# A change to a kernel

A Trainium2 kernel in raw Bass for eight cores. Each change is traced through the code before it is run; then its result is given, and at the end why.

## The inputs

From the reference program:

~~~python
kernel_name = 'mk_seq_preln_d1_jaxref_2048_523892'
def setup_inputs(seed: int = 0):
    np.random.seed(seed)
    _w = jnp.asarray
    def _L0_attn_setup():
        import jax, jax.numpy as jnp
        import numpy as np
        DIM = 2048
        N_HEAD = 16
        HEAD_DIM = DIM // N_HEAD
        key = jax.random.key(seed)
        k1, k2, k3 = jax.random.split(key, 3)
        B, N = (8, 4096)
        x = jax.random.normal(k1, (B, N, DIM), dtype=jnp.float32)
        w_qkv = jax.random.normal(k2, (3 * DIM, DIM), dtype=jnp.float32) * DIM ** (-0.5)
        w_proj = jax.random.normal(k3, (DIM, DIM), dtype=jnp.float32) * DIM ** (-0.5)
        return {'x': x, 'w_qkv': w_qkv, 'w_proj': w_proj}
    _L0_attn_in = _L0_attn_setup()
    def _L0_ffn_setup():
        import jax, jax.numpy as jnp
        import numpy as np
        LHS_BITS = 8
        RHS_BITS = 8
        def fake_quant(x, bits, axes):
            qmax = 2.0 ** (bits - 1) - 1.0
            amax = jnp.max(jnp.abs(x), axis=axes, keepdims=True)
            scale = jnp.where(amax > 0, amax / qmax, jnp.ones_like(amax))
            q = jnp.clip(jnp.round(x / scale), -qmax, qmax) * scale
            return x + jax.lax.stop_gradient(q - x)
        key = jax.random.key(seed)
        k1, k2, k3 = jax.random.split(key, 3)
        B, S, D, F = (4, 2048, 2048, 2048)
        x = jax.random.normal(k1, (B, S, D), dtype=jnp.float32)
        kernel = jax.random.normal(k2, (D, F), dtype=jnp.float32) * (1.0 / np.sqrt(D))
        bias = jax.random.normal(k3, (F,), dtype=jnp.float32) * 0.02
        return {'x': x, 'kernel': kernel, 'bias': bias}
    _L0_ffn_in = _L0_ffn_setup()
    _d = {
        "L0_attn_x": _L0_attn_in["x"],
        "L0_attn_w_qkv": _L0_attn_in["w_qkv"],
        "L0_attn_w_proj": _L0_attn_in["w_proj"],
        "L0_ffn_kernel": _L0_ffn_in["kernel"],
        "L0_ffn_bias": _L0_ffn_in["bias"],
    }
    _x0 = _d["L0_attn_x"]
    _d["L0_attn_x"] = jax.random.normal(jax.random.fold_in(jax.random.key(seed), 1), (1, 8192, 2048), dtype=_x0.dtype)
    del _x0
    return _d
~~~

## The kernel

This version passes the check below. Parts that the changes do not touch are left out, as marked.

~~~python
import numpy as np
import ml_dtypes
import concourse.bass as bass
import concourse.mybir as mybir
from concourse.bass_utils import run_bass_kernel_spmd
BF = ml_dtypes.bfloat16
F32 = mybir.dt.float32
BF16 = mybir.dt.bfloat16
F16 = mybir.dt.float16
I16 = mybir.dt.int16
I8 = mybir.dt.int8
AF = mybir.ActivationFunctionType
ALU = mybir.AluOpType
AX = mybir.AxisListType
NL, D, H, HD, E = 1024, 2048, 16, 128, 6144
NT, NC, NE, NG = 8, 16, 48, 32
SCALE = float(HD) ** -0.5
EPS = 1e-5
GUARD = 1e-30
Q = 1.0 / 127.0
MAGIC = 12582912.0
NW, NX = 6, 4
HEADE, SE0, NP = 4, 6, 18
TAILE = NE - SE0 - 2 * NP
VT = 6
JOBS = ([(e, 0) for e in range(HEADE)] + [(e, 1) for e in range(HEADE)]
        + [(e, h) for e in range(HEADE, SE0) for h in range(2)]
        + [(e, 0) for e in range(NE - TAILE, NE)]
        + [(e, 1) for e in range(NE - TAILE, NE)])
NJ = len(JOBS)
JIDX = {jb: j for j, jb in enumerate(JOBS)}
NH = 2 * SE0
NQ = NJ - TAILE
P0 = TAILE
Y0 = P0 + 32
NS = Y0 + 32
YORD = ([(k, u) for u in range(4) for k in range(2)]
        + [(k, u) for k in range(2, NT) for u in range(4)])
YIDX = {ku: y for y, ku in enumerate(YORD)}
L0, LP = P0 + 5, 6
LASTF = ((0, 2), (2, 3), (3, 4))
LASTC = ((1536, 1792), (1792, 2048), (0, 512), (512, 1024), (1024, 1536))
SLOTB = (0, 1, 5)
def _qbank(j):
    if j >= NQ:
        return SLOTB[(j - NQ) % 3]
    if j >= NH:
        return (j - NH) % 3
    return {8: 5, 9: 1, 10: 3, 11: 2}.get(j, j % 5)
QBANK = [_qbank(j) for j in range(NJ)]
QPREV = [max([i for i in range(j) if QBANK[i] == QBANK[j]], default=None)
         for j in range(NJ)]
def wslot(e):
    if e < NW:
        return e
    if e < NW + NX:
        return e
    return (e - NW - NX) % NW
def wcount(e):
    return 16 * (1 + sum(wslot(i) == wslot(e) for i in range(e)))
PSTEPS = [(0, 0), (5, 1), (9, 2), (15, 3), (19, 4)]
PANEL = {(29 * i + a) // 4: (i, k) for i in range(NC // 2) for a, k in PSTEPS}
SETS = ((0, 1, 2), (4, 3, 5))
ORDER = (1, 5, 6, 2, 7, 3, 4)
def prod(p, m):
    return 7 * p + ORDER.index(m) + 1
def build_program():
    nc = bass.Bass("TRN2", target_bir_lowering=False,
                   dynamic_dma_scratch_size=8192)
    d_xatt = nc.dram_tensor("x_att", [NL, D], F32, kind="ExternalInput").ap()
    d_xres = nc.dram_tensor("x_res", [NL, D], F32, kind="ExternalInput").ap()
    d_wqkv = nc.dram_tensor("wqkv", [128 * NE, D], F32, kind="ExternalInput").ap()
    d_wp = nc.dram_tensor("wp", [512, 8192], F32, kind="ExternalInput").ap()
    d_wk = nc.dram_tensor("wk", [D, D], F32, kind="ExternalInput").ap()
    d_bias = nc.dram_tensor("bias", [1, D], F32, kind="ExternalInput").ap()
    d_ident = nc.dram_tensor("ident", [128, 128], F16, kind="ExternalInput").ap()
    d_idb = nc.dram_tensor("idb", [128, 128], BF16, kind="ExternalInput").ap()
    d_neg = nc.dram_tensor("neg", [128, 128], BF16, kind="ExternalInput").ap()
    d_out = nc.dram_tensor("out", [NL, D], F32, kind="ExternalOutput").ap()
    d_kq = nc.dram_tensor("kq_spill", [512, 8192], I8).ap()
    d_ks = nc.dram_tensor("ks_spill", [1, D], F32).ap()
    d_bq = nc.dram_tensor("bq_spill", [1, D], F32).ap()
    BASE = 8448
    def A(name, shape, dt, offset):
        return nc.alloc_sbuf_tensor_at(name, shape, dt, offset=BASE + offset)
# ... lines 86 to 91 left out
    wqb = [A(f"wqb{i}", [128, 2048], BF16,
             offset=180224 + 4096 * i if i < NW else 98304 + 4096 * (i - NW))
           for i in range(NW + NX)]
    tA = {m: A(f"tA{m}", [128, 4096], F16, offset=o)
          for m, o in ((1, 131072), (2, 139264), (4, 147456))}
    wS = [A(f"wS{m}", [128, 1024], BF16, offset=155648 + 2048 * m)
          for m in range(4)]
    part2 = A("part2", [128, 512], F32, offset=208896)
# ... lines 100 to 139 left out
    def cc(i, n=1):
        return cols[:, i:i + n]
    C_BN = [0, 24]
    C_BN2 = [48, 72]
    C_MV = [96 + 2 * t for t in range(8)]
    C_RS = [112 + t for t in range(8)]
    C_NB = [120 + t for t in range(8)]
    C_KA, C_KS, C_KR = 128, 129, 130
    C_NM = [164, 168]
    C_DEN = [180, 184]
    C_RD = [188, 192]
    C_MV2 = [196 + 2 * t for t in range(8)]
    C_NMU = [212 + t for t in range(8)]
    C_RS2 = [220 + t for t in range(8)]
    C_AM = [228 + t for t in range(8)]
    C_SC = [287 + t for t in range(8)]
    C_RR = [244 + t for t in range(8)]
    C_SX = [252 + t for t in range(8)]
    C_YM = [260, 262]
    C_SY = [268 + t for t in range(8)]
    C_RY = [276 + t for t in range(8)]
    C_EPS = 284
    C_NHALF = 285
    pF = [nc.alloc_psum_tensor(f"pF{i}", [128, 512], F32) for i in range(6)]
    pH = [nc.alloc_psum_tensor(f"pH{i}", [128, 1024], F16) for i in range(2)]
# ... lines 165 to 168 left out
    def S_(name):
        if name not in sems:
            sems[name] = nc.semaphore(name).__enter__()
            cnt[name] = 0
        return sems[name]
    def inc(instr, name, k=1):
        h = S_(name)
        instr.then_inc(h, k)
        cnt[name] += k
        return (name, cnt[name])
    def wt(eng, handle):
        eng.wait_ge(S_(handle[0]), handle[1])
    def xr_half(b, h):
        c0 = 8192 * h + 1024 * b
        return xr[:, c0:c0 + 1024]
    def xr_quarter(b, u):
        c0 = 8192 * (u // 2) + 1024 * b + 512 * (u % 2)
        return xr[:, c0:c0 + 512]
    def xr_cols(b, c0, c1):
        o = 8192 * (c0 // 1024) + 1024 * b + c0 % 1024
        return xr[:, o:o + c1 - c0]
    def xr_tile(b):
        return xr.rearrange("p (h b c) -> p b h c", h=2, b=8)[:, b, :, :]
    def y_int(k):
        return yI[:, 2048 * k:2048 * (k + 1)]
    def halves(tile):
        return tile.rearrange("p (h c) -> p h c", h=2)
    def qkv_dst(e, h):
        T = (qT, kT, vT)[e // 16]
        return T.rearrange("p (x i t) -> p i x t", x=512, i=16, t=2)[
            :, e % 16, 256 * h:256 * h + 256, :]
    def qkv_src(j):
        return pF[QBANK[j]][:, :].rearrange("p (x t) -> p x t", x=256, t=2)
    def at_dst(t, hb):
        n0 = 128 * (t % 4)
        return aT.rearrange("p (h c n) -> p h c n", h=2, c=NC)[
            :, t // 4, 8 * hb:8 * hb + 8, n0:n0 + 128]
    def piece_dst(t, i):
        n0 = 128 * (t % 4) + 32 * i
        return aT.rearrange("p (h c n) -> p h c n", h=2, c=NC)[:, 1, :, n0:n0 + 32]
    def piece_cols(t):
        c0 = 96 + 32 * (t - VT)
        m2 = hst[:, c0:c0 + 8].rearrange("p (i k) -> p i k", i=4)
        return c0, m2, hst[:, c0 + 8:c0 + 12], hst[:, c0 + 12:c0 + 16]
    def pair_cols(p):
        return SE0 + 2 * p, SE0 + 2 * p + 1
    def pair_scale(p):
        return SCALE if SE0 + 2 * p < 16 else 1.0
    def bank_src(i):
        return pF[i][:, :].rearrange("p (x t) -> p x t", x=256, t=2)
    def part_src(p):
        return part[p % 2].rearrange("p (x t) -> p x t", x=256, t=2)
    def w_half(p, i, h):
        return wqb[wslot(pair_cols(p)[i])][:, 1024 * h:1024 * (h + 1)]
    def wait_pair_loaded(eng, p):
        for e in pair_cols(p):
            eng.wait_ge(S_(f"wL{wslot(e)}"), wcount(e))
    def wait_job_evac(eng, j):
        if j % 2 == 0:
            eng.wait_ge(S_("qEvV"), j // 2 + 1)
        else:
            eng.wait_ge(S_("qEvS"), j // 2 + 1)
    with nc.Block() as blk:
# ... lines 232 to 258 left out
                    kqr[ft % 2][:, :]), f"kSp{ft % 2}", 16)
                if ft % 2 == 1:
                    inc(sync.dma_start(d_ks[:, 128 * (ft - 1):128 * (ft + 1)],
                                       kRow[0:1, 0:256]), "kRs", 16)
            inc(sync.dma_start(neg[:, :], d_neg[:, :]), "cN", 16)
            def out_store(k):
                sync.wait_ge(S_("yR"), k + 1)
                if k == NT - 2:
                    sync.wait_ge(S_("yRg"), 1)
                inc(sync.dma_start(
                    d_out[128 * k:128 * (k + 1), :].rearrange(
                        "p (h c) -> p h c", h=2), xr_tile(k)), "oS", 16)
            sync.wait_ge(S_("tO"), NG)
            sync.wait_ge(S_("bSt"), 16)
            inc(sync.dma_start(bqb[:, :], d_bq.partition_broadcast(128)),
                "bqL", 16)
            sync.wait_ge(S_("kRs"), 8 * NC)
            inc(sync.dma_start(ksb[:, :], d_ks.partition_broadcast(128)),
                "ksL", 16)
            for k in range(NT - 1):
                out_store(k)
            k = NT - 1
            for i, (c0, c1) in enumerate(LASTC):
                sync.wait_ge(S_("yRq"), i + 1)
                inc(sync.dma_start(
                    d_out[128 * k:128 * (k + 1), c0:c1],
                    xr_cols(k, c0, c1)), "oS", 16)
            sync.wait_ge(S_("oS"), 16 * (NT + 4))
        @blk.gpsimd
        def _(g):
            def wq_load(e):
                inc(g.dma_start(wqb[wslot(e)][:, :],
                                d_wqkv[128 * e:128 * (e + 1), :]),
                    f"wL{wslot(e)}", 16)
            def wp_load(u, i):
                inc(g.dma_start(wpq[u][:, 2048 * i:2048 * (i + 1)],
                                d_wp[128 * u:128 * (u + 1),
                                     2048 * i:2048 * (i + 1)]),
                    f"wpL{u}", 16)
            def rstd(t):
                g.wait_ge(S_("aVar"), t + 1)
                h = inc(g.tensor_tensor(cc(C_RS[t]), cc(C_MV[t] + 1), cc(C_NHALF),
                                        ALU.pow), "aRs")
                if t < 4:
                    wt(g, h)
                    g.wait_ge(S_("aMu"), t + 1)
                    inc(g.tensor_tensor(cc(C_NB[t]), cc(C_NB[t]), cc(C_RS[t]),
                                        ALU.mult), "aRs")
            def rstd4(t):
                g.wait_ge(S_("aVar"), t + 1)
                _, m2, rs, nb = piece_cols(t)
                h = inc(g.tensor_tensor(rs, m2[:, :, 1],
                                        cc(C_NHALF).broadcast_to([128, 4]),
                                        ALU.pow), "aRs4")
                wt(g, h)
                inc(g.tensor_tensor(nb, m2[:, :, 0], rs, ALU.mult), "aRs4")
            def kq_load(u):
                if u == 0:
                    g.wait_ge(S_("kSp0"), 128)
                    g.wait_ge(S_("kSp1"), 128)
                    g.wait_ge(S_("qMM"), NJ)
                else:
                    g.wait_ge(S_("pMM"), 28 + u)
                inc(g.dma_start(kq[u][:, :], d_kq[128 * u:128 * (u + 1), :],
                                max_dma_last_dim=2048), f"kqL{u}", 16)
            g.wait_ge(S_("vNh"), 1)
            rstd(0)
            for e in range(NW):
                if e < 5:
                    g.wait_ge(S_(f"xL{e + 1}"), 16)
                wq_load(e)
                if e < 5:
                    rstd(e + 1)
                if e == 5:
                    rstd4(6)
                    rstd4(7)
            for e in range(NW, NW + NX):
                wq_load(e)
            for e in range(2):
                g.wait_ge(S_("qMM"), JIDX[(e, 1)] + 1)
                wq_load(e + NW + NX)
            for e in range(2, NW):
                g.wait_ge(S_("qMM"), JIDX[(e, 1)] + 1)
                wq_load(e + NW + NX)
            for p in range(2, NP):
                e = NW + NX + NW + 2 * (p - 2)
                if e < NE:
                    g.wait_ge(S_("sMM"), prod(p, 4))
                    wq_load(e)
                    wq_load(e + 1)
            g.wait_ge(S_("sMM"), prod(NP - 1, 5))
            wp_load(0, 0)
            wp_load(0, 1)
            g.wait_ge(S_("sMM"), prod(NP - 1, 6))
            wp_load(0, 2)
            wp_load(0, 3)
            g.wait_ge(S_("sMM"), prod(NP - 1, 4))
            for i in range(4):
                wp_load(1, i)
            g.wait_ge(S_("kQ"), NC - 1)
            wp_load(2, 0)
            wp_load(2, 1)
            g.wait_ge(S_("kQ"), NC)
            wp_load(2, 2)
            wp_load(2, 3)
            def norm(n):
                g.wait_ge(S_("vRc"), n + 1)
                e3 = Ebuf[n % 2].rearrange("p (j n) -> p j n", j=4)
                rb = cc(C_RD[n % 2], 4).unsqueeze(2).broadcast_to([128, 4, 128])
                inc(g.tensor_tensor(e3, e3, rb, ALU.mult), "gNm")
            for n in range(NG):
                norm(n)
                if n < 4:
                    g.wait_ge(S_("qMM"), JIDX[(NE - TAILE + n, 1)] + 1)
                    wp_load(3, n)
                if n == 16:
                    kq_load(0)
            for u in range(1, 4):
                kq_load(u)
            g.wait_ge(S_("bqL"), 16)
            for y in range(4 * (NT - 1)):
                k, u = YORD[y]
                cs = slice(512 * u, 512 * (u + 1))
                g.wait_ge(S_("yEv"), y + 1)
                inc(g.tensor_tensor(tt[k % 3][:, cs], tt[k % 3][:, cs], bqb[:, cs],
                                    ALU.add), "yB")
            k = NT - 2
            g.wait_ge(S_("yZ"), k + 1)
            h1 = xr_half(k, 1)
            h = inc(g.tensor_scalar(tt[k % 3][:, 1024:2048], y_int(k)[:, 1024:2048],
                                    cc(C_SY[k]), None, ALU.mult), "gS")
            wt(g, h)
            inc(g.tensor_tensor(h1, h1, tt[k % 3][:, 1024:2048], ALU.add), "yRg")
        @blk.scalar
        def _(s):
            def norm(t):
                s.wait_ge(S_("aRs"), 2 * t + 2)
                inc(s.activation(abuf[t % 4][:, :], xbuf[t][:, :], AF.Identity,
                                 bias=cc(C_NB[t]), scale=cc(C_RS[t])), "aN")
            def norm4(t):
                s.wait_ge(S_("aRs4"), 2 * (t - VT) + 2)
                s.wait_ge(S_("aT"), 2 * (t - 3))
                _, _, rs, nb = piece_cols(t)
                for i in range(4):
                    cs = slice(512 * i, 512 * (i + 1))
                    inc(s.activation(abuf[t % 4][:, cs], xbuf[t][:, cs], AF.Identity,
                                     bias=nb[:, i:i + 1], scale=rs[:, i:i + 1]), "aN4")
            def at_evac(t):
                s.wait_ge(S_("aT"), 2 * t + 2)
                src = pH[1][:, :].rearrange("p (c n) -> p c n", c=8)
                inc(s.copy(at_dst(t, 1), src), "aEvS")
            def q_evac(j):
                e, h = JOBS[j]
                s.wait_ge(S_("qMM"), j + 1)
                if e < 16:
                    inc(s.activation(qkv_dst(e, h), qkv_src(j), AF.Copy,
                                     scale=SCALE), "qEvS" if j % 2 else "qEvV")
                else:
                    inc(s.copy(qkv_dst(e, h), qkv_src(j)), "qEvS")
            def u_seed(p):
                b1, b2, _ = SETS[p % 2]
                s.wait_ge(S_("sMM"), prod(p, 1))
                if p >= 2:
                    s.wait_ge(S_("sC12"), p - 1)
                else:
                    wait_job_evac(s, (9, 10)[p])
                inc(s.copy(pF[b2][:, :], pF[b1][:, :]), "sU1")
            def m5_part(p):
                s.wait_ge(S_("sMM"), prod(p, 5))
                inc(s.activation(part[p % 2][:, :], pB[p % 2], AF.Copy,
                                 scale=pair_scale(p)), "sP5")
            def u2_seed(p):
                _, b2, b3 = SETS[p % 2]
                s.wait_ge(S_("sMM"), prod(p, 6))
                if p < 2:
                    wait_job_evac(s, (11, 8)[p])
                inc(s.copy(pF[b3][:, :], pF[b2][:, :]), "sU2")
            def c11(p):
                e1, _ = pair_cols(p)
                if e1 == 16:
                    s.wait_ge(S_("bSt"), 16)
                s.wait_ge(S_("sMM"), prod(p, 2))
                inc(s.activation(qkv_dst(e1, 0), bank_src(SETS[p % 2][0]), AF.Copy,
                                 scale=pair_scale(p)), "sC11")
            def u3_part(p):
                s.wait_ge(S_("sMM"), prod(p, 7))
                if p >= 1:
                    s.wait_ge(S_("sC22"), p)
                inc(s.activation(part2[:, :], pF[SETS[p % 2][2]][:, :], AF.Copy,
                                 scale=pair_scale(p)), "sU3")
            def c21(p):
                _, e2 = pair_cols(p)
                s.wait_ge(S_("sMM"), prod(p, 4))
                inc(s.activation(qkv_dst(e2, 0), bank_src(SETS[p % 2][2]), AF.Copy,
                                 scale=pair_scale(p)), "sC21")
            def exps(g):
                s.wait_ge(S_("vMx"), g + 1)
                if g >= 2:
                    s.wait_ge(S_("vTr"), g - 1)
                for j in range(4):
                    cs = slice(128 * j, 128 * (j + 1))
                    i = s.activation(Ebuf[g % 2][:, cs], pF[3 + g % 2][:, cs],
                                     AF.Exp, bias=cc(C_NM[g % 2] + j),
                                     accum_out=cc(C_DEN[g % 2] + j))
                inc(i, "sEx")
            def mask(g):
                if g == 0:
                    s.wait_ge(S_("cN"), 16)
                    s.wait_ge(S_("sC12"), NP)
                if g >= 2:
                    s.wait_ge(S_("sEx"), g - 1)
                inc(s.copy(pF[3 + g % 2].rearrange("p (j n) -> p j n", j=4),
                           neg[:, :].unsqueeze(1).broadcast_to([128, 4, 128])), "sMk")
            def xres_load(b):
                s.wait_ge(S_("tS"), 4 * b + 4)
                s.wait_ge(S_("vP"), 2 * b + 2)
                inc(s.dma_start(
                    xr_tile(b), d_xres[128 * b:128 * (b + 1), :].rearrange(
                        "p (h c) -> p h c", h=2)), f"xrL{b}", 16)
            def st_evac(g):
                s.wait_ge(S_("tO"), g + 1)
                inc(s.copy(sT[:, 512 * g:512 * (g + 1)], pF[2][:, :]), "sSt")
            def lt_evac(n):
                s.wait_ge(S_("lT"), n + 1)
                inc(s.copy(xqT[:, 1024 * n:1024 * (n + 1)], pL), "lE")
            def l_center(b, h):
                cs = slice(1024 * h, 1024 * (h + 1))
                if h == 0:
                    s.wait_ge(S_("lMu"), b + 1)
                    if b >= 1:
                        s.wait_ge(S_("lQ"), 2 * b)
                inc(s.activation(zb[:, cs], xr_half(b, h), AF.Identity,
                                 bias=cc(C_NMU[b])), "lC")
            def l_rstd(b):
                h = inc(s.activation(cc(C_RS2[b]), cc(C_MV2[b] + 1), AF.Ln,
                                     bias=cc(C_EPS)), "sS")
                wt(s, h)
                inc(s.activation(cc(C_RS2[b]), cc(C_RS2[b]), AF.Exp,
                                 scale=-0.5), "lRs")
            def l_round(b, h):
                cs = slice(1024 * h, 1024 * (h + 1))
                if h == 0:
                    s.wait_ge(S_("lR"), b + 1)
                inc(s.activation(zb[:, cs], zb[:, cs], AF.Copy,
                                 bias=MAGIC, scale=cc(C_RR[b])), "lZ")
            def y_round(k):
                s.wait_ge(S_("yS"), k + 1)
                inc(s.activation(y_int(k), tt[k % 3][:, :], AF.Relu,
                                 scale=cc(C_RY[k])), "yZ")
# ... lines 508 to 523 left out
            for j in range(5, NH, 2):
                q_evac(j)
            for p in range(NP):
                u_seed(p)
                m5_part(p)
# ... lines 529 to 536 left out
            for sl in range(NS + 2):
                if 1 <= sl <= TAILE and (NQ + sl - 1) % 2 == 1:
                    q_evac(NQ + sl - 1)
                b, r = (sl - L0) // LP, (sl - L0) % LP
# ... lines 541 to 547 left out
                b2, r2 = (sl - L0 - 7) // LP, (sl - L0 - 7) % LP
                if 0 <= b2 < NT and r2 in (0, 2):
                    lt_evac(2 * b2 + r2 // 2)
                if 2 <= sl < NG + 2:
                    st_evac(sl - 2)
                if sl < NG and sl % 4 == 3:
                    xres_load(sl // 4)
                if sl + 2 < NG:
                    mask(sl + 2)
                if 0 <= b < NT and r == 0:
                    l_rstd(b)
                r = sl - Y0 - 5
                if r in (3, 4):
                    y_round(r - 3)
                if r >= 8 and r % 4 == 0 and r // 4 < NT - 1:
                    y_round(r // 4)
            k = NT - 1
# ... lines 565 to 570 left out
        def _(v):
            def stats(t):
# ... lines 573 to 580 left out
                wt(v, h)
                inc(v.tensor_scalar(cc(C_MV[t] + 1), cc(C_MV[t] + 1), EPS, None,
                                    ALU.add), "aVar")
                if t < 4:
                    inc(v.tensor_scalar(cc(C_NB[t]), cc(C_MV[t]), -1.0, None,
                                        ALU.mult), "aMu")
            def norm(t):
                v.wait_ge(S_("aRs"), t + 5)
                v.wait_ge(S_("aT"), 2 * (t - 3))
                inc(v.tensor_scalar(abuf[t % 4][:, :], xbuf[t][:, :], cc(C_MV[t]),
                                    cc(C_RS[t]), ALU.subtract, ALU.mult), "aN")
            def stats4(t):
                v.wait_ge(S_(f"xL{t}"), 16)
# ... lines 594 to 610 left out
                wt(v, h)
                h0 = inc(v.tensor_scalar(m2[0:32, :, 0], m2[0:32, :, 0], -1.0, None,
                                         ALU.mult), "vS")
                h1 = inc(v.tensor_scalar(m2[0:32, :, 1], m2[0:32, :, 1], EPS, None,
                                         ALU.add), "vS")
                wt(v, h0)
# ... lines 617 to 621 left out
            def x_transp(t):
                for i in range(4):
                    v.wait_ge(S_("aN4"), 4 * (t - VT) + i + 1)
                    inc(v.transpose(piece_dst(t, i),
                                    abuf[t % 4][:, 512 * i:512 * (i + 1)]), "aTd")
            def at_evac(t, both=False):
                v.wait_ge(S_("aT"), 2 * t + 1)
                src = pH[0][:, :].rearrange("p (c n) -> p c n", c=8)
                inc(v.tensor_copy(at_dst(t, 0), src), "aEvV")
                if both:
                    v.wait_ge(S_("aT"), 2 * t + 2)
                    src = pH[1][:, :].rearrange("p (c n) -> p c n", c=8)
                    inc(v.tensor_copy(at_dst(t, 1), src), "aEvS")
            def q_evac(j):
                e, h = JOBS[j]
                v.wait_ge(S_("qMM"), j + 1)
                if e < 16:
                    inc(v.tensor_scalar(qkv_dst(e, h), qkv_src(j), SCALE, None,
                                        ALU.mult), "qEvV")
                else:
                    inc(v.tensor_copy(qkv_dst(e, h), qkv_src(j)), "qEvV")
            def scale_of(amax, sc, rc, name):
                h = inc(v.tensor_scalar(sc, amax, Q, GUARD, ALU.mult, ALU.max),
                        "vS")
                wt(v, h)
                return inc(v.reciprocal(rc, sc), name)
            def bias_max():
                v.wait_ge(S_("bL"), 16)
                h = inc(v.reduce_max(cc(C_KA), bia[:, :], AX.X,
                                     apply_absolute_value=True), "vS")
                wt(v, h)
                return scale_of(cc(C_KA), cc(C_KS), cc(C_KR), "vS")
            def bias_round(h):
                wt(v, h)
                return inc(v.tensor_scalar(bia[:, :], bia[:, :],
                                           cc(C_KR), MAGIC, ALU.mult, ALU.add),
                           "vS")
            def bias_back(h):
                wt(v, h)
                inc(v.tensor_scalar(bia[:, :], bia[:, :], MAGIC,
                                    cc(C_KS), ALU.subtract, ALU.mult), "bQ")
            def k_max(ft):
                v.wait_ge(S_(f"kL{ft % 2}"), 16 * (ft // 2 + 1))
                c0 = 128 * (ft % 2)
                w3 = wkf[ft % 2].rearrange("p (c n) -> p n c", c=NC)
                return inc(v.reduce_max(kM[:, c0:c0 + 128], w3, AX.X,
                                        apply_absolute_value=True), "vS")
# ... lines 669 to 693 left out
                                          kSm[0:32, 40:56]), "vS")
                wt(v, h)
                h = inc(v.tensor_copy(
                    kE.rearrange("p (j n) -> p j n", j=16),
                    kSm[:, 40:56].unsqueeze(2).broadcast_to([128, 16, 32])),
                    "vS")
                wt(v, h)
                if i >= 1:
                    v.wait_ge(S_("kRs"), 16 * i)
                return inc(v.transpose(kRow[:, :], kE[:, :]), "vS")
            def k_quant(ft, h):
                wt(v, h)
                if ft >= 2:
                    v.wait_ge(S_(f"kSp{ft % 2}"), 16 * (ft // 2))
                c0 = 256 + 128 * (ft % 2)
                rb = kRow[:, c0:c0 + 128].unsqueeze(1).broadcast_to([128, NC, 128])
                inc(v.tensor_tensor(kqr[ft % 2].rearrange("p (c n) -> p c n", c=NC),
                                    wkf[ft % 2].rearrange("p (c n) -> p c n", c=NC),
                                    rb, ALU.mult), "kQ")
            kh = {}
            def panel(spot):
                if spot not in PANEL:
                    return
                i, k = PANEL[spot]
                if k < 2:
                    kh[k] = k_max(2 * i + k)
                elif k == 2:
                    kh[2] = k_scale(i, kh[0], kh[1])
                else:
                    k_quant(2 * i + k - 3, kh[2])
            def x_sum(m):
                a11, a21, a12, a22 = (aT[:, 4096 * i:4096 * (i + 1)]
                                      for i in range(4))
                if m == 2:
                    v.wait_ge(S_("vSx"), 1)
                elif m == 4:
                    v.wait_ge(S_("vSx"), 2)
                elif m == 3:
                    v.wait_ge(S_("qMM"), NH)
                    v.wait_ge(S_("vSx"), 3)
                out, i0, i1 = {
                    1: (tA[1][:, :], a12, a11),
                    2: (tA[2][:, :], a22, tA[1][:, :]),
                    4: (tA[4][:, :], a21, tA[2][:, :]),
                    3: (a12, a22, a12)}[m]
                inc(v.tensor_tensor(out, i0, i1, ALU.subtract), "vSx")
            def x_back():
                a12, a22 = (aT[:, 4096 * i:4096 * (i + 1)] for i in (2, 3))
                v.wait_ge(S_("sMM"), prod(NP - 1, 7))
                inc(v.tensor_tensor(a12, a22, a12, ALU.subtract), "vXb")
            def w_sum(p, m):
                a11, a12 = w_half(p, 0, 0), w_half(p, 0, 1)
                a21, a22 = w_half(p, 1, 0), w_half(p, 1, 1)
                if m == 0:
                    wait_pair_loaded(v, p)
                elif m == 1:
                    v.wait_ge(S_("wS"), 4 * p + 1)
                elif m == 3:
                    v.wait_ge(S_("wS"), 4 * p + 2)
                if p >= 1:
                    v.wait_ge(S_("sMM"), prod(p - 1, (5, 6, 7, 3)[m]))
                i0, i1, op = ((a21, a22, ALU.add),
                              (wS[0][:, :], a11, ALU.subtract),
                              (a11, a21, ALU.subtract),
                              (a12, wS[1][:, :], ALU.subtract))[m]
                inc(v.tensor_tensor(wS[m][:, :], i0, i1, op), "wS")
            def c22(p):
                e1, e2 = pair_cols(p)
                if e1 == 16:
                    v.wait_ge(S_("bSt"), 16)
                v.wait_ge(S_("sMM"), prod(p, 5))
                v.wait_ge(S_("sU3"), p + 1)
                inc(v.scalar_tensor_tensor(
                    qkv_dst(e2, 1), pB[p % 2].rearrange(
                        "p (x t) -> p x t", x=256, t=2), pair_scale(p),
                    part2.rearrange("p (x t) -> p x t", x=256, t=2),
                    ALU.mult, ALU.add), "sC22")
            def c12(p):
                e1, _ = pair_cols(p)
                v.wait_ge(S_("sMM"), prod(p, 3))
                v.wait_ge(S_("sP5"), p + 1)
                inc(v.scalar_tensor_tensor(
                    qkv_dst(e1, 1), bank_src(SETS[p % 2][1]), pair_scale(p),
                    part_src(p), ALU.mult, ALU.add), "sC12")
            def row_max(g):
                v.wait_ge(S_("tS"), g + 1)
                inc(v.tensor_reduce(
                    cc(C_NM[g % 2], 4),
                    pF[3 + g % 2].rearrange("p (j n) -> p j n", j=4), AX.X,
                    ALU.max, negate=True), "vMx")
            def a_recip(g):
                v.wait_ge(S_("sEx"), g + 1)
                if g >= 2:
                    v.wait_ge(S_("gNm"), g - 1)
                inc(v.reciprocal(cc(C_RD[g % 2], 4), cc(C_DEN[g % 2], 4)),
                    "vRc")
            def a_transp(g):
                v.wait_ge(S_("gNm"), g + 1)
                if g == 0:
                    v.wait_ge(S_("kRs"), 8 * NC)
                if g >= 2:
                    v.wait_ge(S_("tO"), g - 1)
                inc(v.transpose(aTT[g % 2][:, :], Ebuf[g % 2][:, :]), "vTr")
            def v8_evac(m):
                v.wait_ge(S_("vP"), m + 1)
                if m >= 4:
                    v.wait_ge(S_("tO"), 2 * m - 6)
                inc(v.tensor_copy(
                    V8[(m // 2) % 2][:, 1024 * (m % 2):1024 * (m % 2) + 1024],
                    pV), "vE")
            def p_evac(b, u):
                v.wait_ge(S_("pMM"), 4 * b + u + 1)
                if u == 0:
                    v.wait_ge(S_(f"xrL{b}"), 16)
                xq4 = xr_quarter(b, u)
                h = inc(v.tensor_tensor(xq4, pF[SLOTB[(P0 + 4 * b + u) % 3]][:, :], xq4,
                                        ALU.add), "pEv")
                wt(v, h)
                return inc(v.bn_stats(cc(C_BN2[b % 2] + 6 * u, 6), xq4), "vS")
            def l_mean(b, h):
                wt(v, h)
                h = inc(v.bn_aggr(cc(C_MV2[b], 2), cc(C_BN2[b % 2], 24)), "vS")
                wt(v, h)
                inc(v.tensor_scalar(cc(C_NMU[b]), cc(C_MV2[b]), -1.0, None,
                                    ALU.mult), "lMu")
            def l_max(b, h):
                cs = slice(1024 * h, 1024 * (h + 1))
                v.wait_ge(S_("lC"), 2 * b + h + 1)
                return inc(v.reduce_max(cc(C_AM[b] + 8 * h), zb[:, cs], AX.X,
                                        apply_absolute_value=True), "vS")
            def l_scale(b, h0, h1):
                wt(v, h0)
                wt(v, h1)
                h = inc(v.tensor_tensor(cc(C_AM[b]), cc(C_AM[b]),
                                        cc(C_AM[b] + 8), ALU.max), "vS")
                wt(v, h)
                scale_of(cc(C_AM[b]), cc(C_SC[b]), cc(C_RR[b]), "lR")
                v.wait_ge(S_("lRs"), b + 1)
                inc(v.tensor_tensor(cc(C_SX[b]), cc(C_SC[b]), cc(C_RS2[b]),
                                    ALU.mult), "lSx")
            def l_quant(b, h):
                cs = slice(1024 * h, 1024 * (h + 1))
                v.wait_ge(S_("lZ"), 2 * b + h + 1)
                if b >= 1:
                    v.wait_ge(S_("lT"), 2 * b - 1 + h)
                inc(v.tensor_scalar(qx[:, cs], zb[:, cs], MAGIC, None,
                                    ALU.subtract), "lQ")
            def y_evac(k, u):
                y = YIDX[(k, u)]
                v.wait_ge(S_("yMM"), y + 1)
                if u == 0:
                    v.wait_ge(S_("lSx"), k + 1)
                if k == 0 and u == 0:
                    v.wait_ge(S_("ksL"), 16)
                cs = slice(512 * u, 512 * (u + 1))
                return inc(v.scalar_tensor_tensor(
                    tt[k % 3][:, cs], pF[y % 4][:, :], cc(C_SX[k]),
                    ksb[:, cs], ALU.mult, ALU.mult), "yEv")
            def y_bias(h, cs):
                wt(v, h)
                t7 = tt[(NT - 1) % 3][:, cs]
                return inc(v.tensor_tensor(t7, t7, bqb[:, cs], ALU.add), "vS")
            def y_scale(k):
                v.wait_ge(S_("yB"), YIDX[(k, 3)] + 1)
                h = inc(v.reduce_max(cc(C_YM[k % 2]), tt[k % 3][:, :], AX.X),
                        "vS")
                wt(v, h)
                scale_of(cc(C_YM[k % 2]), cc(C_SY[k]), cc(C_RY[k]), "yS")
            def y_add_half(k):
                v.wait_ge(S_("yZ"), k + 1)
                h0 = xr_half(k, 0)
                inc(v.scalar_tensor_tensor(h0, y_int(k)[:, 0:1024], cc(C_SY[k]), h0,
                                           ALU.mult, ALU.add), "yR")
            def y_add(k):
                v.wait_ge(S_("yZ"), k + 1)
                inc(v.scalar_tensor_tensor(xr_tile(k), halves(y_int(k)),
                                           cc(C_SY[k]), xr_tile(k), ALU.mult,
                                           ALU.add), "yR")
            inc(v.memset(cc(C_EPS), EPS), "aVar0")
            inc(v.memset(cc(C_NHALF), -0.5), "vNh")
            inc(v.memset(aTT[0][:, :], 0.0), "vZ")
            stats(0)
            stats(1)
            at_evac(0)
            stats(2)
            at_evac(1)
            stats(3)
            at_evac(2, both=True)
            stats(4)
            at_evac(3)
            norm(4)
            q_evac(0)
            stats(5)
            at_evac(4)
            norm(5)
            at_evac(5)
            stats4(6)
            stats4(7)
            x_transp(6)
            x_transp(7)
            v.wait_ge(S_("qEvV"), 2)
            for j in range(4, NH, 2):
                q_evac(j)
                if j >= 6:
                    x_sum({6: 1, 8: 2, 10: 4}[j])
                if j == 8:
                    w_sum(0, 0)
                    w_sum(0, 1)
            x_sum(3)
            w_sum(0, 2)
            w_sum(0, 3)
            for p in range(NP):
                if p + 1 < NP:
                    w_sum(p + 1, 0)
                    w_sum(p + 1, 1)
                panel(3 * p)
                c22(p)
                if p + 1 < NP:
                    w_sum(p + 1, 2)
                panel(3 * p + 1)
                if p == 0:
                    h_b = bias_max()
                elif p == 2:
                    h_b = bias_round(h_b)
                elif p == 4:
                    bias_back(h_b)
                elif p == NP - 1:
                    x_back()
                c12(p)
                if p + 1 < NP:
                    w_sum(p + 1, 3)
                panel(3 * p + 2)
            for j in range(NH, NQ):
                if j % 2 == 0:
                    q_evac(j)
                panel(3 * NP + j - NH)
            for sl in range(NS + 1):
                if sl < NG:
                    row_max(sl)
                if 1 <= sl <= NG:
                    a_transp(sl - 1)
                f = sl - 1
                if 0 <= f < TAILE and (NQ + f) % 2 == 0:
                    q_evac(NQ + f)
                if P0 <= f < Y0:
                    b, u = (f - P0) // 4, (f - P0) % 4
                    h_bn = p_evac(b, u)
                    if u == 3:
                        l_mean(b, h_bn)
                if sl < NG and sl % 2 == 1:
                    v8_evac(sl // 2)
                if Y0 <= f < NS - 1:
                    k, u = YORD[f - Y0]
                    h_ev = y_evac(k, u)
                    if f > Y0 and YORD[f - Y0 - 1][1] == 3:
                        y_scale(YORD[f - Y0 - 1][0])
                    if k == NT - 1:
                        h_ev = y_bias(h_ev, slice(512 * u, 512 * (u + 1)))
                    if k == NT - 1 and u >= 1:
                        if u == 1:
                            wt(v, h_ev)
                            h_y0 = inc(v.reduce_max(
                                cc(C_YM[k % 2] + 1), tt[k % 3][:, 0:1024], AX.X),
                                "vS")
                        if u == 2:
                            wt(v, h_ev)
                            h_y1 = inc(v.reduce_max(
                                cc(C_YM[k % 2] + 2), tt[k % 3][:, 1024:1536],
                                AX.X), "vS")
                if sl < NG:
                    a_recip(sl)
                b, r = (sl - L0) // LP, (sl - L0) % LP
                if 0 <= b < NT:
                    if r == 1:
                        h_l0 = l_max(b, 0)
# ... lines 969 to 973 left out
                if r in (3, 4):
                    y_add(r - 3)
                if r >= 8 and r % 4 == 0 and r // 4 < NT - 2:
                    y_add(r // 4)
                if sl == NS - 2:
# ... lines 979 to 1015 left out
        def _(tn):
# ... lines 1017 to 1027 left out
            def q_part(j, c0, c1):
                e, h = JOBS[j]
                if c0 == 0:
                    if h == 0:
                        tn.wait_ge(S_(f"wL{wslot(e)}"), wcount(e))
                    if QPREV[j] is not None:
                        wait_job_evac(tn, QPREV[j])
                    if j == NH:
                        tn.wait_ge(S_("sC11"), NP - 1)
                    elif j == NH + 1:
                        tn.wait_ge(S_("sC12"), NP - 1)
                    elif j == NH + 2:
                        tn.wait_ge(S_("sC21"), NP - 1)
                    elif j == NQ:
                        tn.wait_ge(S_("vXb"), 1)
                    elif j == NQ + 2:
                        tn.wait_ge(S_("sC21"), NP)
                for c in range(c0, c1):
                    mm = tn.matmul(pF[QBANK[j]][:, :],
                                   wqb[wslot(e)][:, 128 * c:128 * (c + 1)],
                                   aT[:, 8192 * h + 512 * c:
                                      8192 * h + 512 * (c + 1)],
                                   start=(c == 0), stop=(c == NC - 1))
                if c1 == NC:
                    inc(mm, "qMM")
            def q_tiles(j, t0, t1, a=0, b=NC):
                e, h = JOBS[j]
                tn.wait_ge(S_(f"wL{wslot(e)}"), 16)
                if t0 == 0 and QPREV[j] is not None:
                    wait_job_evac(tn, QPREV[j])
                if 4 * h + t1 <= VT:
                    tn.wait_ge(S_("aEvV"), 4 * h + t1)
                    tn.wait_ge(S_("aEvS"), 4 * h + t1)
                else:
                    tn.wait_ge(S_("aTd"), 4 * (4 * h + t1 - VT))
                for c in range(a, b):
                    c0 = 8192 * h + 512 * c
                    mm = tn.matmul(pF[QBANK[j]][:, 128 * t0:128 * t1],
                                   wqb[wslot(e)][:, 128 * c:128 * (c + 1)],
                                   aT[:, c0 + 128 * t0:c0 + 128 * t1],
                                   start=(c == 0), stop=(c == NC - 1))
                if t1 == 4 and b == NC:
                    inc(mm, "qMM")
            def product(p, m):
                b1, b2, b3 = (pF[i][:, :] for i in SETS[p % 2])
                a11, a21, t3, a22 = (aT[:, 4096 * i:4096 * (i + 1)]
                                     for i in range(4))
                w, x, bank = {
                    1: (w_half(p, 0, 0), a11, b1),
                    5: (wS[0][:, :], tA[1][:, :], pB[p % 2]),
                    6: (wS[1][:, :], tA[2][:, :], b2),
                    2: (w_half(p, 0, 1), a21, b1),
                    7: (wS[2][:, :], t3, b3),
                    3: (wS[3][:, :], a22, b2),
                    4: (w_half(p, 1, 1), tA[4][:, :], b3)}[m]
                if m == 1:
                    wait_pair_loaded(tn, p)
                    if p >= 2:
                        tn.wait_ge(S_("sC11"), p - 1)
                    else:
                        wait_job_evac(tn, (5, 4)[p])
                elif m == 5:
                    tn.wait_ge(S_("wS"), 4 * p + 1)
                    if p >= 2:
                        tn.wait_ge(S_("sC22"), p - 1)
                    elif p == 0:
                        tn.wait_ge(S_("vSx"), 1)
                        tn.wait_ge(S_("aEvV"), VT)
                        tn.wait_ge(S_("aEvS"), VT)
                elif m == 6:
                    tn.wait_ge(S_("wS"), 4 * p + 2)
                    tn.wait_ge(S_("sU1"), p + 1)
                    if p == 0:
                        tn.wait_ge(S_("vSx"), 2)
                elif m == 2:
                    tn.wait_ge(S_("sU1"), p + 1)
                elif m == 7:
                    tn.wait_ge(S_("wS"), 4 * p + 3)
                    tn.wait_ge(S_("sU2"), p + 1)
                    if p == 0:
                        tn.wait_ge(S_("vSx"), 4)
                elif m == 3:
                    tn.wait_ge(S_("wS"), 4 * p + 4)
                    tn.wait_ge(S_("sU2"), p + 1)
                else:
                    tn.wait_ge(S_("sU3"), p + 1)
                first = m in (1, 5)
                for c in range(NC // 2):
                    mm = tn.matmul(bank, w[:, 128 * c:128 * (c + 1)],
                                   x[:, 512 * c:512 * (c + 1)],
                                   start=first and c == 0, stop=c == NC // 2 - 1,
                                   skip_group_check=not first)
                inc(mm, "sMM")
            def scores(g):
                if g == 0:
                    tn.wait_ge(S_("qEvV"), NQ // 2)
                    tn.wait_ge(S_("qEvS"), NQ // 2)
                    tn.wait_ge(S_("sC11"), NP)
                    tn.wait_ge(S_("sC21"), NP)
                if g == 16:
                    tn.wait_ge(S_("qEvV"), NJ // 2)
                    tn.wait_ge(S_("qEvS"), NJ // 2)
                    tn.wait_ge(S_("sC12"), NP)
                    tn.wait_ge(S_("sC22"), NP)
                tn.wait_ge(S_("sMk"), g + 1)
                for j in range(4):
                    out = pF[3 + g % 2][:, 128 * j:128 * (j + 1)]
                    c0 = 512 * g + 128 * j
                    mm = tn.matmul(out, qT[:, c0:c0 + 128], kT[:, c0:c0 + 128],
                                   start=False, stop=True, skip_group_check=True)
                inc(mm, "tS")
            def v_transpose(m):
                if m == 0:
                    tn.wait_ge(S_("cI"), 16)
                    tn.wait_ge(S_("sC22"), NP)
                else:
                    tn.wait_ge(S_("vE"), m)
                for j in range(8):
                    c0 = 1024 * m + 128 * j
                    tr = tn.transpose(pV[:, 128 * j:128 * (j + 1)],
                                      vT[:, c0:c0 + 128], idb[:, :])
                inc(tr, "vP")
            def l_transpose(n):
                tn.wait_ge(S_("lQ"), n + 1)
                if n >= 1:
                    tn.wait_ge(S_("lE"), n)
                for j in range(8):
                    c0 = 1024 * (n % 2) + 128 * j
                    tr = tn.transpose(pL[:, 128 * j:128 * (j + 1)],
                                      qx[:, c0:c0 + 128], idb[:, :])
                inc(tr, "lT")
            def av(g):
                tn.wait_ge(S_("vTr"), g + 1)
                if g % 2 == 0:
                    tn.wait_ge(S_("vE"), g // 2 + 1)
                if g >= 1:
                    tn.wait_ge(S_("sSt"), g)
                for j in range(4):
                    cs = slice(128 * j, 128 * (j + 1))
# ... lines 1167 to 1171 left out
            def p_part(b, u, c0, c1):
# ... lines 1173 to 1182 left out
                for m in range(c0, c1):
                    if u == 0 and m == 12:
                        tn.wait_ge(S_("sSt"), 4 * b + 4)
                    mm = tn.matmul(pF[SLOTB[f % 3]][:, :],
# ... lines 1187 to 1233 left out
            def warm(n):
                for i in range(n):
                    tn.matmul(pF[5][:, :], aTT[0][:, 0:128], aTT[0][:, :],
                              start=True, stop=True)
# ... lines 1238 to 1269 left out
            q_part(11, 0, NC)
            for p in range(NP):
                for m in ORDER:
                    product(p, m)
            for j in range(NH, NQ):
                q_part(j, 0, NC)
            for sl in range(NS):
                if 1 <= sl < NG:
                    scores(sl)
                for half in range(2):
                    c0, c1 = 8 * half, 8 * half + 8
                    if sl == 0 and half == 1:
                        scores(0)
                    if half == 1 and sl < NG and sl % 2 == 1:
                        v_transpose(sl // 2)
                    b2, r2 = (sl - L0 - 6) // LP, (sl - L0 - 6) % LP
                    if half == 1 and 0 <= b2 < NT and r2 in (0, 2):
                        l_transpose(2 * b2 + r2 // 2)
                    if sl < P0:
# ... lines 1289 to 1293 left out
                    elif half == 0:
                        y_last()
                    if half == 1 and 2 <= sl <= NG + 1:
                        av(sl - 2)
    return nc
_CACHE = {}
def _host_inputs(L0_attn_x, L0_attn_w_qkv, L0_attn_w_proj, L0_ffn_kernel,
# ... lines 1301 to 1303 left out
    Wqkv = np.ascontiguousarray(
        Wqkv.reshape(NE, 128, 4, NC, 32).transpose(0, 2, 4, 3, 1)).reshape(128 * NE, D)
    Wp = np.asarray(L0_attn_w_proj, dtype=np.float32).reshape(4, 512, NC, 128)
    Wp = np.ascontiguousarray(Wp.transpose(0, 3, 2, 1)).reshape(512, 8192)
# ... lines 1308 to 1314 left out
    tok = 2 * (np.arange(128) // 32) + np.arange(128) % 2
    m[tok[:, None] == tok[None, :]] = 0.0
    neg = m.astype(BF)
    a2 = np.arange(2)
    a4 = np.arange(4)
    a8 = np.arange(8)
    a16 = np.arange(16)
    toks = (128 * a8[:, None, None] + a16[None, :, None]
            + 16 * a8[None, None, :]).reshape(-1)
    in_maps, rows_all = [], []
    for k in range(8):
        rows = (a16[None, None, :, None] * 512 + 64 * k
                + 8 * a8[:, None, None, None] + 2 * a4[None, :, None, None]
                + a2[None, None, None, :]).reshape(-1)
        rows_all.append(rows)
        xa = x[1024 * k + toks]
# ... lines 1331 to 1342 left out
def kernel(L0_attn_x, L0_attn_w_qkv, L0_attn_w_proj, L0_ffn_kernel, L0_ffn_bias):
    in_maps, rows_all = _host_inputs(L0_attn_x, L0_attn_w_qkv, L0_attn_w_proj,
                                     L0_ffn_kernel, L0_ffn_bias)
    if "p" not in _CACHE:
        _CACHE["p"] = build_program()
    res = run_bass_kernel_spmd(_CACHE["p"], in_maps, core_ids=list(range(8)))
    out = np.empty((1, 8192, 2048), dtype=np.float32)
    for k in range(8):
        out[0, rows_all[k]] = res.results[k]["out"]
    return out
~~~

## The check

Each version is built for the chip and then run in the instruction-level simulator with its race detector on. The run must end, and the outputs must be finite and agree with the reference within bounds. A version can fail by a data race, a semaphore race, a deadlock, NaN or inf, wrong values, a read of memory that it has not written, or a refusal by the build. The simulator fills memory that was never written with NaN and refuses most reads of bytes that still belong to an earlier tile.

## Change 1, to the kernel above

~~~diff
--- before.py
+++ after.py
@@ -312,6 +312,12 @@
                                         ALU.pow), "aRs4")
                 wt(g, h)
                 inc(g.tensor_tensor(nb, m2[:, :, 0], rs, ALU.mult), "aRs4")
+            def w_third(p):
+                wait_pair_loaded(g, p)
+                if p >= 1:
+                    g.wait_ge(S_("sMM"), prod(p - 1, 7))
+                inc(g.tensor_tensor(wS[2][:, :], w_half(p, 0, 0), w_half(p, 1, 0),
+                                    ALU.subtract), "wSg")
             def kq_load(u):
                 if u == 0:
                     g.wait_ge(S_("kSp0"), 128)
@@ -337,13 +343,17 @@
             for e in range(2):
                 g.wait_ge(S_("qMM"), JIDX[(e, 1)] + 1)
                 wq_load(e + NW + NX)
+            w_third(0)
             for e in range(2, NW):
                 g.wait_ge(S_("qMM"), JIDX[(e, 1)] + 1)
                 wq_load(e + NW + NX)
-            for p in range(2, NP):
-                e = NW + NX + NW + 2 * (p - 2)
-                if e < NE:
-                    g.wait_ge(S_("sMM"), prod(p, 4))
+            w_third(1)
+            for p in range(2, NP + 1):
+                if p < NP:
+                    w_third(p)
+                e = NW + NX + NW + 2 * (p - 3)
+                if p >= 3 and e < NE:
+                    g.wait_ge(S_("sMM"), prod(p - 1, 4))
                     wq_load(e)
                     wq_load(e + 1)
             g.wait_ge(S_("sMM"), prod(NP - 1, 5))
@@ -747,14 +757,14 @@
                 if m == 0:
                     wait_pair_loaded(v, p)
                 elif m == 1:
-                    v.wait_ge(S_("wS"), 4 * p + 1)
+                    v.wait_ge(S_("wS"), 3 * p + 1)
                 elif m == 3:
-                    v.wait_ge(S_("wS"), 4 * p + 2)
+                    v.wait_ge(S_("wS"), 3 * p + 2)
                 if p >= 1:
-                    v.wait_ge(S_("sMM"), prod(p - 1, (5, 6, 7, 3)[m]))
+                    v.wait_ge(S_("sMM"), prod(p - 1, (5, 6, 0, 3)[m]))
                 i0, i1, op = ((a21, a22, ALU.add),
                               (wS[0][:, :], a11, ALU.subtract),
-                              (a11, a21, ALU.subtract),
+                              None,
                               (a12, wS[1][:, :], ALU.subtract))[m]
                 inc(v.tensor_tensor(wS[m][:, :], i0, i1, op), "wS")
             def c22(p):
@@ -900,7 +910,6 @@
                     w_sum(0, 0)
                     w_sum(0, 1)
             x_sum(3)
-            w_sum(0, 2)
             w_sum(0, 3)
             for p in range(NP):
                 if p + 1 < NP:
@@ -908,8 +917,6 @@
                     w_sum(p + 1, 1)
                 panel(3 * p)
                 c22(p)
-                if p + 1 < NP:
-                    w_sum(p + 1, 2)
                 panel(3 * p + 1)
                 if p == 0:
                     h_b = bias_max()
@@ -1087,7 +1094,7 @@
                     else:
                         wait_job_evac(tn, (5, 4)[p])
                 elif m == 5:
-                    tn.wait_ge(S_("wS"), 4 * p + 1)
+                    tn.wait_ge(S_("wS"), 3 * p + 1)
                     if p >= 2:
                         tn.wait_ge(S_("sC22"), p - 1)
                     elif p == 0:
@@ -1095,19 +1102,19 @@
                         tn.wait_ge(S_("aEvV"), VT)
                         tn.wait_ge(S_("aEvS"), VT)
                 elif m == 6:
-                    tn.wait_ge(S_("wS"), 4 * p + 2)
+                    tn.wait_ge(S_("wS"), 3 * p + 2)
                     tn.wait_ge(S_("sU1"), p + 1)
                     if p == 0:
                         tn.wait_ge(S_("vSx"), 2)
                 elif m == 2:
                     tn.wait_ge(S_("sU1"), p + 1)
                 elif m == 7:
-                    tn.wait_ge(S_("wS"), 4 * p + 3)
+                    tn.wait_ge(S_("wSg"), p + 1)
                     tn.wait_ge(S_("sU2"), p + 1)
                     if p == 0:
                         tn.wait_ge(S_("vSx"), 4)
                 elif m == 3:
-                    tn.wait_ge(S_("wS"), 4 * p + 4)
+                    tn.wait_ge(S_("wS"), 3 * p + 3)
                     tn.wait_ge(S_("sU2"), p + 1)
                 else:
                     tn.wait_ge(S_("sU3"), p + 1)
~~~

### Trace

1. The diff, hunk by hunk.
 - gpsimd gains `w_third(p)`: waits for the pair's `wL`, then `sMM` at `prod(p-1,7)` when p>=1; writes `wS[2]` from two `w_half` views; increments `wSg`.
 - gpsimd order: `w_third(0)` after the loads of e=10,11; `w_third(1)` after e=12..15; the load loop runs p=2..18 with `w_third(p)` first and the load index shifted to p-3, gated by `prod(p-1,4)`.
 - `w_sum`: `wS` waits become 3p+1 and 3p+2; the m=2 entries become 0 and `None`.
 - vector: `w_sum(0,2)` and `w_sum(p+1,2)` are removed.
 - tensor `product`: m=5 waits `wS` 3p+1, m=6 3p+2, m=3 3p+3, and m=7 waits `wSg` p+1.

2. Legality of the new instruction. `wS[2]` is [128,1024] BF16; `w_half(p,i,0)` is columns 0..1023 of a [128,2048] BF16 slot. All three operands are SBUF, starting at partition 0. The Trainium skill's GPSIMD reference lists two-input elementwise work as slower on that engine than on VectorE, but available, and forbids PSUM operands. The operands keep the order of the removed entry `(a11, a21, ALU.subtract)`, so the value is the same. No SBUF is added, only one semaphore name.

3. `wS` counts. Vector issues (0,0),(0,1),(0,3): values 1,2,3. Then in trip p=0: (1,0),(1,1),(1,3): 4,5,6. For p=1, product 5 waits 4, product 6 waits 5, product 3 waits 6, each the right sum. At p=17 the values are 52,53,54. `w_sum(p,1)` waits 3p+1 and `w_sum(p,3)` waits 3p+2, the increments of the sums they read. All increments come from vector, in queue order. Does any call still reach m=2 and unpack `None`? Both callers are deleted, and `prod(p - 1, (5, 6, 0, 3)[m])` selects before calling `ORDER.index`, so 0 is never looked up.

4. First trip of `w_third`. Pair 0 is e=6,7, slots 6 and 7, `wcount` 16. Those loads are issued in the `range(NW, NW + NX)` loop, ahead on the same queue. Before it, gpsimd has passed `qMM >= JIDX[(1,1)]+1`. JOBS has (0..3,0) at 0..3 and (0..3,1) at 4..7, so this is 6. Nothing in products is needed for it, so `wSg`=1 can always be reached.

5. Is `wS[2]` now written too early? Its bytes are 159744..161791 in the offset space; the old write came after `x_sum(3)`, at qMM 12. The map of the other buffers is left out, so earlier tenants cannot be named. The natural candidates are `xbuf` and `abuf`. At qMM 6, job 5 (half 1) has consumed `aT` for tiles 4..7. `q_tiles` with h=1, t1=4 requires `aTd` 4*(8-6)=8, so every `x_transp` read of `abuf` is complete; each of those waited on `aN4`, so the ScalarE reads of `xbuf[6]` and `xbuf[7]` are complete. Tiles 0..5 reached `aT` through `aEvV` and `aEvS`. The whole input stage is therefore behind that wait, and the early write closes for those tenants.

6. Reuse of `wS[2]`. `w_third(1)` waits `sMM >= prod(0,7)` = 5, the completion of the only reader, `7: (wS[2][:, :], t3, b3)`. For p=9 it is 7*8+5=61; for p=17, 117. The reader waits `wSg >= p+1`, and the increment is on the subtract itself. The GPSIMD reference says completion for writes means the data landed on all eight cores, so the cross-engine read is covered. No Pool instruction reads `wS[2]`, so its caution about consecutive Pool instructions has no object here.

7. Source slots, where the removed same-engine order could matter: can a load overwrite a slot while gpsimd is still reading it? Queue position alone is not enough, since a DMA issue is not held by the previous Pool instruction. Pair 2 is e=10,11 in slots 0,1; its successor e=16,17 is loaded in trip p=3 behind `prod(2,4)` = 21. Product 4 is last in ORDER, after product 7, which waited `wSg >= 3`. So load ← sMM 21 ← product(2,7) ← `w_third(2)` closes it. Vector's reads by `w_sum(2,3)` are covered by product 3 in the same way. Slots 6..9 receive no further `wq_load`, since `wslot` wraps modulo 6 from e=10.

8. The shifted loop. Trip p=2 does only `w_third(2)`. p=3: `w_third(3)`, then e=16. p=10: `w_third(10)`, sMM 70, e=30,31. p=17: `w_third(17)`, e=44. p=18: no `w_third`, sMM 126, e=46,47. The old loop loaded e=46 at p=17 behind `prod(17,4)` = 126, so each load keeps its old gate and the last index is unchanged.

9. Deadlock. Pair q is e=6+2q and for q>=5 is loaded in trip q-2, gated by `prod(q-3,4)`; `w_third(q)` runs at trip q. q=5: loaded at trip 3, used at trip 5. q=17: e=40, trip 15. Does anything before the load in a trip need that load? At trip 3, `w_third(3)` needs pair 3 (e=12,13, loaded earlier) and `prod(2,7)`=19, which needs `wSg` 3 from trip 2. `w_third(1)` needs sMM 5, fed by `wSg` 1, issued earlier. Product(0,7) also needs `vSx` 4 and `sU2` 1; neither depends on a later gpsimd item. The four loads e=12..15 between the first two thirds wait only on qMM 7,8,10,12, all before any product. No cycle appears.

10. Waits that disappeared with the vector block. `w_sum(p+1,2)` held vector at `prod(p,7)` before `panel(3p+1)` and `c12(p)`. `c12` waits `prod(p,3)`, later than 7, by itself; `x_back` waits `prod(NP - 1, 7)` by itself; `k_max` waits `kL`. On PE, the old 4p+3 also implied `c22(p-1)` had run. What leaned on that? `pB[p%2]` reuse is held by `sC22` p-1 in m=5, and `part2` by `sC22` p in `u3_part`. Product 7's bank b3 is held by `sU2`; product 3 still waits a vector sum issued after `c12(p-1)`. No printed access loses its order.

11. End of the `wS` region. `wp_load(1, ...)` waits `prod(17,4)`, which follows product(17,7) and hence `w_third(17)`. The earlier `wp_load(0, ...)` calls now come after trip 18's wait on the same 126, so they are late, not early. Where `wpq` lies is not printed, and these waits cover every product input.

12. Weighing. Slot reuse, semaphore counts, the loop bounds and the queue cycle all close. The riskiest new access is the early gpsimd write of `wS[2]` at qMM 6, closed by `aTd` 8 behind job 5; next is the gpsimd read of rotating slots, closed by `wSg` at product 7 before `prod(p-1,4)`. Some risk remains in the unprinted layout and in unprinted users of `wS`. The forecast is a pass.

Verdict before the run: it passes the check (chance of passing: 90 in 100).

### Result

The version passed the check. It also gave the right result on a Trainium2 chip.

## Why change 1 passed

A near version deadlocked:

~~~text
DeadlockException: Deadlock detected!
simulate(): machine quiescent with 5 timeline(s) still parked — deadlock:
  Core 0: PE is stuck at I-4807 (EventSemaphore, just before kernel.py:1052): wL0 (Sem132) is 112 and must be >= 128. Everything found on this core that adds to it has run; PL I-385 (DMACopy, kernel.py:290) is the last in program order.
  Core 0: SP is stuck at I-192 (EventSemaphore, just before kernel.py:273): tO (Sem121) is 0 and must be >= 32. PE I-4930 (Matmult, kernel.py:1174) would add 1, but comes 123 instructions after I-4807, where PE is stuck; 31 more instructions would add to it.
[cut]
~~~

From that version to this one:

~~~diff
--- before.py
+++ after.py
@@ -349,6 +349,7 @@
                 wq_load(e + NW + NX)
             w_third(1)
-            for p in range(2, NP):
-                w_third(p)
+            for p in range(2, NP + 1):
+                if p < NP:
+                    w_third(p)
                 e = NW + NX + NW + 2 * (p - 3)
                 if p >= 3 and e < NE:
~~~

The change was easiest to break where the load loop was shifted. The old loop used index `p - 2` and gate `prod(p, 4)`. The new loop uses `e = NW + NX + NW + 2 * (p - 3)` behind `prod(p - 1, 4)`, so the range needs one more trip.

`for p in range(2, NP + 1)` supplies it: trip 18 waits for `sMM` 126 and loads e=46 and 47. `if p < NP` skips `w_third(18)`, whose pair does not exist.

The near version stopped at `range(2, NP)`, so trip 17's e=44 and 45 were its last pair. Slot 0 takes e=0, 10, 16, 22, 28, 34, 40 and 46: eight loads, 128 counts. Without e=46 there are seven, 112.

The message says `wL0 (Sem132) is 112 and must be >= 128`, and that everything adding to it has run. In the printed code only `q_part(16, ...)`, job (46, 0), asks for 128 on slot 0, through `wcount(e)`: the last product pair's e=40 asks for 112. SP, parked on `tO`, is downstream of PE. The deciding rule comes from the code and the message: a wait completes only if its increments are issued.

Elsewhere, `wSg` orders each subtract before product 7, and `prod(p - 1, 4)` follows it, so no load overwrites a slot Pool still reads.

The trace in hindsight. The forecast was right. Step 8 decided it: it ran trip 18 with `sMM` 126 and e=46, 47, exactly what the near version lacks; step 9's pair arithmetic supports it.

One inference is false. Step 11 notes that the `wp_load(0, ...)` calls "now come after trip 18's wait on the same 126", which is true, and infers that they are late. They are no later than before: they already came after 126, since the old trip 17 waited on `prod(17, 4)`, as step 8 itself says.

Step 5 rested on a guess about which buffers had held the `wS[2]` bytes, and on left-out lines that choose `q_tiles` for job 5. The pass shows no fault there in the simulator and the chip run gave the right result, but neither identifies those tenants.

To carry over. When a load loop's index is shifted by one trip, list the last elements loaded under the new range and compare each slot's total increments with the largest `wcount` waited for.
